# A change to a kernel

A Trainium2 kernel in raw Bass. Each change is traced through the code before it is run; then its result is given, and at the end why.

## The inputs

From the reference program:

~~~python
kernel_name = 'mk_xattn_seq_d4_seqx_r8_91b437'
~~~

The reference program's inputs, by name, type and shape:

~~~text
x: float32 [32, 64, 128]
ctx_1024: float32 [32, 64, 128]
mask_SxS2_ik0: int32 [64, 64]
mask_Bx1x1xS2_if1: int32 [32, 1, 1, 64]
mask_Bx1xSxS2_ff0: float32 [32, 1, 64, 64]
L0_xattn_Wq: float32 [128, 128]
L0_xattn_bq: float32 [128]
L0_xattn_Wk: float32 [128, 128]
L0_xattn_bk: float32 [128]
L0_xattn_Wv: float32 [128, 128]
L0_xattn_bv: float32 [128]
L0_xattn_Wo: float32 [128, 128]
L0_xattn_bo: float32 [128]
L0_xattn_ln_gamma: float32 [128]
L0_xattn_ln_beta: float32 [128]
L1_xattn_self_wq: float32 [128, 128]
L1_xattn_self_bq: float32 [128]
L1_xattn_self_wk: float32 [128, 128]
L1_xattn_self_bk: float32 [128]
L1_xattn_self_wv: float32 [128, 128]
L1_xattn_self_bv: float32 [128]
L1_xattn_self_wo: float32 [128, 128]
L1_xattn_self_bo: float32 [128]
L1_xattn_cross_wq: float32 [128, 128]
L1_xattn_cross_bq: float32 [128]
L1_xattn_cross_wk: float32 [128, 128]
L1_xattn_cross_bk: float32 [128]
L1_xattn_cross_wv: float32 [128, 128]
L1_xattn_cross_bv: float32 [128]
L1_xattn_cross_wo: float32 [128, 128]
L1_xattn_cross_bo: float32 [128]
L1_xattn_ff_w1: float32 [128, 512]
L1_xattn_ff_b1: float32 [512]
L1_xattn_ff_w2: float32 [512, 128]
L1_xattn_ff_b2: float32 [128]
L1_xattn_n1_g: float32 [128]
L1_xattn_n1_b: float32 [128]
L1_xattn_n2_g: float32 [128]
L1_xattn_n2_b: float32 [128]
L1_xattn_n3_g: float32 [128]
L1_xattn_n3_b: float32 [128]
L2_xattn_Wt: float32 [128, 128]
L2_xattn_bt: float32 [128]
L2_xattn_Wv: float32 [128, 128]
L2_xattn_bv: float32 [128]
L2_xattn_Wg: float32 [128, 256]
L2_xattn_bg: float32 [128]
L2_xattn_gamma: float32 [128]
L2_xattn_beta: float32 [128]
L3_xattn_ln1_w: float32 [128]
L3_xattn_ln2_w: float32 [128]
L3_xattn_Wq: float32 [128, 1024]
L3_xattn_Wk: float32 [128, 256]
L3_xattn_Wv: float32 [128, 256]
L3_xattn_Wo: float32 [1024, 128]
L3_xattn_Wgate: float32 [128, 512]
L3_xattn_Wup: float32 [128, 512]
L3_xattn_Wdown: float32 [512, 128]
~~~

## The kernel

This version passes the check below. Parts that the changes do not touch are left out, as marked.

~~~python
from contextlib import ExitStack
import numpy as np
import concourse.bass as bass
from concourse import mybir
F32 = mybir.dt.float32
BF16 = mybir.dt.bfloat16
I32 = mybir.dt.int32
ALU = mybir.AluOpType
ACT = mybir.ActivationFunctionType
AX = mybir.AxisListType
B, S, D = 32, 64, 128
H, DH = 16, 8
GB = 4
GT = GB * S
NG = B // GB
NT = B * S // 128
TG = GT // 128
NPH = 3
NP = H // 2
FF = 512
FT = FF // 128
NKV, HD3 = 4, 64
NQ3 = H // 2
MASKED = -float(2 ** 60)
LN_EPS, RMS_EPS, Q_EPS = 1e-5, 1e-6, 1e-5
SC8 = float(DH) ** -0.5
CV = {n: i for i, n in enumerate(
    ["g0", "b0"] + [f"{k}{p}" for p in range(NPH) for k in ("bq", "bk", "bv")] + [f"b1_{i}" for i in range(FT)]
    + ["bt", "bvis", "bg", "ln1", "ln2"])}
RV = {n: i for i, n in enumerate(["bo0", "bo1", "bo2", "b2", "g1", "be1", "g2", "be2", "g3", "be3", "g4", "be4"])}
C_ID, C_E2, C_E1, C_H2, C_PAIR, C_ROPEQ, C_COS, C_SIN, C_END = 0, 128, 256, 384, 386, 394, 522, 586, 650
NK3 = NKV * HD3
S_BANK, PT_BANK, PV_BANK, A_BANK, B_BANK = (0, 1, 2), (3, 4), 5, 6, 7
S3_BANK, PT3_BANK, RING = (0, 1), 3, (6, 7, 4, 2)
def constants():
# ... lines 36 to 48 left out
    cos, sin = np.cos(ang).T.astype(np.float32), np.sin(ang).T.astype(np.float32)
    sin = np.concatenate([-sin[:HD3 // 2], sin[HD3 // 2:]], 0)
    c[:, C_ROPEQ:C_ROPEQ + 2 * S] = np.tile(np.concatenate([cos, sin], 1), (2, 1)) * np.float32(HD3 ** -0.5)
# ... lines 52 to 54 left out
def build(nc, dr, out):
    with ExitStack() as ctx:
        def sb(name, shape, dt=F32):
            return ctx.enter_context(nc.sbuf_tensor(name, shape, dt))
        def sem(name):
            return ctx.enter_context(nc.semaphore(name))
        x_all = sb("x_all", [128, NT, D])
        wide = sb("wide", [128, 2 * GB * H * S])
        q3 = wide[:, 0:4096].rearrange("p (a b m q) -> p a b m q", a=2, b=GB, m=NQ3)
        k3 = wide[:, 4096:6144].rearrange("p (a b n k) -> p a b n k", a=2, b=GB, n=NKV)
        qc = wide[:, 6144:7168].rearrange("p (a c b q) -> p a c b q", a=2, c=2, b=GB)
        xn_all = wide[:, 0:NT * D].rearrange("p (n d) -> p n d", d=D)
        ctx_t = wide[:, 2048:4096]
        r_op = wide[:, 4096:8192].rearrange("p (a b n k) -> p a b n k", a=2, b=GB, n=NP)
        blocks = sb("blocks", [128, 3584])
        v3 = blocks[:, 0:2048].rearrange("p (a b n d) -> p a b n d", a=2, b=GB, n=2)
        v_bd = blocks[:, 0:2048].rearrange("p (a b d) -> p a b d", a=2, b=GB * NP)
        l_op = blocks[:, 2048:3072].rearrange("p (a b n q) -> p a b n q", a=2, b=GB, n=2)
        k_t = blocks[:, 3072:3584].rearrange("p (a k) -> p a k", a=2)
        late = sb("late", [128, 2 * 8 * GT])
# ... lines 75 to 78 left out
        cst = sb("cst", [128, C_END])
        cv = sb("cv", [128, len(CV)])
        rv = sb("rv", [128, len(RV), D])
        idb = sb("idb", [128, 3, 128], BF16)
        ones = sb("ones", [128, 128])
        wa = sb("wa", [128, NPH, 4, 128])
        w1 = sb("w1", [128, FF])
        w2 = sb("w2", [128, FT, D])
        wl2 = sb("wl2", [128, 4, D])
        wq3 = sb("wq3", [128, H, 128])
        wk3 = sb("wk3", [128, NK3])
        wv3 = sb("wv3", [128, NKV * HD3])
        wo3 = sb("wo3", [128, 8, D])
        wg3 = sb("wg3", [128, 2, FF])
        wd3 = sb("wd3", [128, FT, D])
        mself = sb("mself", [128, S], I32)
        bself = sb("bself", [128, S], BF16)
        bcross = sb("bcross", [128, B * S], BF16)
        m3a = sb("m3a", [128, B, S], BF16)
# ... lines 98 to 165 left out
        ps = ctx.enter_context(nc.psum_tensor("ps", [128, 8, 512], F32))
        ident = cst[:, C_ID:C_ID + 128]
        A, Bk, PV = ps[:, A_BANK, :], ps[:, B_BANK, :], ps[:, PV_BANK, :]
        def col(name):
            i = CV[name]
            return cv[:, i:i + 1]
        def row(name, n=TG):
            return rv[:, RV[name], :].unsqueeze(1).to_broadcast([128, n, D])
        names = """ld_x0 ld_x ld_small ld_rv ld_w0 ld_wa ld_ctx0 ld_ctx ld_w ld_m ld_w3 cst_bf quant q_sum q_abs q_gam q_gc ones_set vz pz
            ln0_mv ln0_ve ln0_r ln0 m_bias m3_split
            pe_in act_in pe_qk dve_l dve_k dve_r pe_v dve_v pe_s dve_max pe_sm act_exp pe_pt act_pt pe_pv act_ot
            pe_ot dve_rc dve_atok pe_at act_at pe_o pool_res dve_y dve_st dve_mv dve_ve pool_r dve_yn pool_yg pool_x
            f_in f_ine f_h f_g f_o f_y f_st f_mv f_ve f_r f_yn f_yg f_x f_res
            v_sum v_mean v_pe v_evac v_half g_max g_max2 g_exp g_er g_sc g_gp g_sig g_w g_f
            g_st g_mv g_ve g_r g_yn g_yg g_x
            h_sq h_ms h_r h_n p_use d_use a_use d_kr d_q s3 s3m s3x s3e s3s s3r s3n t3 t3e pv3 pv3e
            m_sq m_ms m_r m_n m_th st_out""".split()
        sm = {n: sem(n) for n in names}
        block = ctx.enter_context(nc.Block())
        STEPS = (
            (("l_in", 3), ("md", -3), ("in", 1), ("l_text", 3), ("q0", 1), ("l_back", 2), ("q1", 1)),
            (("k", 1), ("q2", 1), ("q3", 1), ("l_gate", 3), ("q4", 1), ("m_in", -2)),
            (("mg0", -2), ("mu0", -2), ("q5", 1), ("kt", 1), ("q6", 1)),
            (("q7", 1), ("mg1", -2), ("mu1", -2), ("v", 1), ("out", -1)),
        )
        ROUNDS = range(-3, NG + 3)
        EARLY = {2: ((-3, 0),), 3: ((-3, 1),), 4: ((-3, 2),), 5: ((-3, 3),), 6: ((-2, 0),), 7: ((-2, 1),), 8: ((-2, 2), (-2, 3))}
        NEARLY = 7
        BY_ACT = ("in", "l_in", "l_text", "l_gate", "l_back", "kt", "v", "m_in")
        def step(r, u):
            return [(what, r + d) for what, d in STEPS[u] if 0 <= r + d < NG]
        order = [use for r in ROUNDS for u in range(GB) for use in step(r, u)]
        slot = {use: n for n, use in enumerate(order)}
        def filled(what, g):
            return slot[what, g] + 1
        def ring_bank(n):
            return (4, 7)[n % 2] if n < NEARLY else RING[n % len(RING)]
        def before(n):
            return max((m for m in range(n) if ring_bank(m) == ring_bank(n)), default=None)
        def bank_of(what, g):
            return ps[:, ring_bank(slot[what, g]), :]
        def released(what, g):
            mine = what in BY_ACT
            return (sm["a_use" if mine else "d_use"],
                    sum((w in BY_ACT) == mine for w, _ in order[:slot[what, g] + 1]))
        NW = NPH * NG
        NS = NPH * B
        def v_slot(u, c, h2):
            return (u % 2) * 16 + (u // 2) * 8 + 2 * c + h2
        @block.sync
        def _(eng):
            x_v = dr["x_tok"].rearrange("(n p) d -> p n d", p=128)
            wa_v = wa[:, :, :, :].rearrange("p a b c -> p (a b c)")
            eng.dma_start(wa_v[:, 0:4 * 128], dr["wa"][:, 0:4 * 128]).then_inc(sm["ld_w0"], 16)
            eng.dma_start(x_all[:, 0:TG, :], x_v[:, 0:TG, :]).then_inc(sm["ld_x0"], 16)
            eng.dma_start(ctx_t[:, 0:GT], dr["ctx_t"][:, 0:GT]).then_inc(sm["ld_ctx0"], 16)
            eng.dma_start(x_all[:, TG:NT, :], x_v[:, TG:NT, :]).then_inc(sm["ld_x"], 16)
            eng.dma_start(ctx_t[:, GT:], dr["ctx_t"][:, GT:]).then_inc(sm["ld_ctx"], 16)
            eng.dma_start(wa_v[:, 4 * 128:], dr["wa"][:, 4 * 128:]).then_inc(sm["ld_wa"], 16)
            eng.dma_start(mself[0:S, :], dr["mask_self"]).then_inc(sm["ld_m"], 16)
            eng.dma_start(mself[S:128, :], dr["mask_self"]).then_inc(sm["ld_m"], 16)
            eng.dma_start(mcross[:, :], dr["mask_cross"].partition_broadcast(128)).then_inc(sm["ld_m"], 16)
            eng.dma_start(w1[:, :], dr["w1"]).then_inc(sm["ld_w"], 16)
            eng.dma_start(w2[:, :, :], dr["w2"].rearrange("(t p) n -> p t n", p=128)).then_inc(sm["ld_w"], 16)
            eng.dma_start(wl2[:, :, :].rearrange("p a b -> p (a b)"), dr["wl2"]).then_inc(sm["ld_w"], 16)
            m3_src = dr["mask_l3"].rearrange("b q k -> q b k")
            for half in range(2):
                eng.dma_start(m3[half * S:(half + 1) * S, :, :], m3_src).then_inc(sm["ld_w3"], 16)
            eng.dma_start(ctx_tok[:, :, :], dr["ctx_tok"].rearrange("(n p) d -> p n d", p=128)).then_inc(sm["ld_w3"], 16)
            for t, n in ((wq3[:, :, :].rearrange("p a b -> p (a b)"), "wq3"),
                         (wk3[:, :], "wk3"),
                         (wv3[:, :], "wv3"), (wo3[:, :, :].rearrange("p a b -> p (a b)"), "wo3"),
                         (wg3[:, :, :].rearrange("p a b -> p (a b)"), "wg3"),
                         (wd3[:, :, :].rearrange("p a b -> p (a b)"), "wd3")):
                eng.dma_start(t, dr[n]).then_inc(sm["ld_w3"], 16)
            o_v = out.rearrange("(n p) d -> p n d", p=128)
            for g in range(NG):
                eng.wait_ge(*released("md", g))
                eng.dma_start(o_v[:, TG * g:TG * g + TG, :], x_all[:, TG * g:TG * g + TG, :])\
                   .then_inc(sm["st_out"], 16)
            eng.wait_ge(sm["st_out"], 16 * NG)
        LD_W3 = 16 * 9
        @block.tensor
        def _(pe):
            mm = nc.tensor.matmul
            pe.wait_ge(sm["ones_set"], 1)
            pe.wait_ge(sm["q_abs"], 1)
            mm(PV[:, 0:4], ones[:, :], qs[:, :], start=True, stop=True).then_inc(sm["q_sum"], 1)
            pe.wait_ge(sm["ld_small"], 32)
# ... lines 255 to 269 left out
            def kv_src(w):
                ph, g = divmod(w, NG)
                return in_t[:, w % 2, :] if ph == 1 else ctx_t[:, g * GT:g * GT + GT]
            def project_qk(w):
                ph = w // NG
                pe.wait_ge(sm["act_in"], w + 1)
                if w == 0:
                    pe.wait_ge(sm["quant"], 1)
                    pe.wait_ge(sm["ld_ctx0"], 16)
                elif w == 1:
                    pe.wait_ge(sm["ld_ctx"], 16)
                elif w == NG:
                    pe.wait_ge(sm["ld_wa"], 16)
                mm(A[:, 0:GT], wa[:, ph, 0, :], in_t[:, w % 2, :], start=True, stop=True)
                mm(A[:, GT:2 * GT], wa[:, ph, 1, :], kv_src(w), start=True, stop=True).then_inc(sm["pe_qk"], 1)
            def project_v(w):
                ph = w // NG
                pe.wait_ge(sm["dve_k"], w + 1)
                for t in range(TG):
                    ins = mm(A[:, t * 128:t * 128 + 128], kv_src(w)[:, t * 128:t * 128 + 128], wa[:, ph, 2, :],
                             start=True, stop=True)
                ins.then_inc(sm["pe_v"], 1)
# ... lines 292 to 313 left out
            def subtract_max(t):
                pe.wait_ge(sm["dve_max"], t + 1)
                mm(ps[:, S_BANK[t % 3], :], idb[:, 0, :], negm[:, t % 4, :].unsqueeze(2).to_broadcast([128, NP, S]),
                   start=False, stop=True, skip_group_check=True).then_inc(sm["pe_sm"], 1)
            def transpose_probs(t):
                pe.wait_ge(sm["act_exp"], t + 1)
                if t >= 2:
                    pe.wait_ge(sm["act_pt"], t - 1)
                for c in range(4):
                    ins = nc.tensor.transpose(ps[:, PT_BANK[t % 2], c * 128:c * 128 + 128],
                                              probs[:, t % 2, c * 128:c * 128 + 128], ident)
                ins.then_inc(sm["pe_pt"], 1)
# ... lines 326 to 339 left out
            def out_tokens(w):
                pe.wait_ge(sm["act_ot"], GB * (w + 1))
                if w >= 1:
                    pe.wait_ge(sm["dve_y"], w)
                for t in range(TG):
                    for h2 in range(2):
                        n = 2 * t + h2
                        ins = nc.tensor.transpose(Bk[:, n * 128:n * 128 + 128],
                                                  o_t[:, w % 2, t, h2, :], ident)
                ins.then_inc(sm["pe_ot"], 1)
            def out_features(w):
                pe.wait_ge(sm["dve_atok"], w + 1)
                for t in range(TG):
                    ins = nc.tensor.transpose(Bk[:, t * 128:t * 128 + 128], a_tok[:, w % 2, t, :], ident)
                ins.then_inc(sm["pe_at"], 1)
            def project_out(w):
                pe.wait_ge(sm["act_at"], w + 1)
                for t in range(TG):
                    ins = mm(Bk[:, t * 128:t * 128 + 128], a_t[:, w % 2, t * 128:t * 128 + 128], wa[:, w // NG, 3, :],
                             start=True, stop=True)
                ins.then_inc(sm["pe_o"], 1)
# ... lines 361 to 387 left out
            def mlp_in(g):
                pe.wait_ge(sm["pool_x"], NG + g + 1)
                for t in range(TG):
                    ins = nc.tensor.transpose(ps[:, PT_BANK[0], t * 128:t * 128 + 128], x_all[:, TG * g + t, :], ident)
                ins.then_inc(sm["f_in"], 1)
            def mlp_up(g):
                pe.wait_ge(sm["f_ine"], g + 1)
                if g >= 2:
                    pe.wait_ge(sm["f_g"], 2 * g - 2)
                for i in range(FT):
                    bank = ((0, 1), (2, 5))[g % 2][i // 2]
                    ins = mm(ps[:, bank, (i % 2) * GT:(i % 2) * GT + GT], w1[:, i * 128:i * 128 + 128], in_t[:, g % 2, :],
                             start=True, stop=True, skip_group_check=True)
                    if i % 2:
                        ins.then_inc(sm["f_h"], 1)
            def mlp_down(g):
                pe.wait_ge(sm["f_g"], 2 * g + 2)
                if g >= 1:
                    pe.wait_ge(sm["f_y"], g)
                for t in range(TG):
                    for i in range(FT):
                        ins = mm(ps[:, A_BANK, t * 128:t * 128 + 128], h_t[:, g % 2, i, t * 128:t * 128 + 128],
                                 w2[:, i, :], start=(i == 0), stop=(i == FT - 1), skip_group_check=True)
                ins.then_inc(sm["f_o"], 1)
# ... lines 412 to 431 left out
            def part_q(g, i):
                if i == 0:
                    pe.wait_ge(*released("in", g))
                for j in range(2):
                    ins = mm(bank_of(f"q{i}", g)[:, j * GT:j * GT + GT], wq3[:, 2 * i + j, :], hn_t[:, g % 2, 0:GT],
                             start=True, stop=True, skip_group_check=True)
                return ins
            def part_kv(what, g):
                for i in range(TG):
                    ins = mm(bank_of(what, g)[:, i * NK3:i * NK3 + NK3], hn_t[:, g % 2, GT + i * 128:GT + i * 128 + 128],
                             (wk3 if what == "k" else wv3)[:, :], start=True, stop=True, skip_group_check=True)
                return ins
            def part_out(g):
                pe.wait_ge(sm["pv3e"], GB * (g + 1))
                for t in range(TG):
                    for i in range(8):
                        ins = mm(bank_of("out", g)[:, t * 128:t * 128 + 128], a3_t[:, g % 2, i, t * 128:t * 128 + 128],
                                 wo3[:, i, :], start=(i == 0), stop=(i == 7), skip_group_check=True)
                return ins
            def part_text(g):
                pe.wait_ge(*released("l_in", g))
                return mm(bank_of("l_text", g)[:, 0:GT], wl2[:, 0, :], xl_t[:, g % 2, :], start=True, stop=True)
            def part_gate(g):
                pe.wait_ge(*released("l_text", g))
                bank = bank_of("l_gate", g)
                for b in range(GB):
                    n = g * GB + b
                    mm(bank[:, GT + b * S:GT + b * S + S], vp[:, n:n + 1].to_broadcast([128, 128]),
                       tp_t[:, g % 2, b * S:b * S + S], start=True, stop=True, skip_group_check=True)
                return mm(bank[:, 0:GT], wl2[:, 2, :], tp_t[:, g % 2, :], start=True, stop=True, skip_group_check=True)
            def part_gate_up(g, j, i):
                if (j, i) == (0, 0):
                    pe.wait_ge(*released("m_in", g))
                for c in range(2):
                    f = 2 * i + c
                    ins = mm(bank_of(("mg", "mu")[j] + str(i), g)[:, c * GT:c * GT + GT], wg3[:, j, f * 128:f * 128 + 128],
                             hm_t[:, g % 2, :], start=True, stop=True, skip_group_check=True)
                return ins
            def part_down(g):
                pe.wait_ge(*released("mu1", g))
                for t in range(TG):
                    for i in range(FT):
                        ins = mm(bank_of("md", g)[:, t * 128:t * 128 + 128], h3[:, i, t * 128:t * 128 + 128], wd3[:, i, :],
                                 start=(i == 0), stop=(i == FT - 1), skip_group_check=True)
                return ins
            def fill(what, g):
                n = slot[what, g]
                if before(n) is not None:
                    pe.wait_ge(*released(*order[before(n)]))
                elif n == 1:
                    pe.wait_ge(sm["dve_y"], NW)
# ... lines 483 to 497 left out
                    ins = part_down(g)
                else:
                    ins = part_gate_up(g, "gu".index(what[1]), int(what[2]))
                ins.then_inc(sm["p_use"], 1)
            def scores3(t):
                g, u = divmod(t, GB)
                gs = g % 2
                bank = ps[:, S3_BANK[t % 2], :]
                if u == 0:
                    pe.wait_ge(sm["d_q"], NQ3 * (g + 1))
                    pe.wait_ge(*released("kt", g))
                if t >= 2:
                    pe.wait_ge(sm["s3x"], t - 1)
                mm(bank, idb[:, 1, :], m3a[:, t, :].unsqueeze(1).to_broadcast([128, NP, S]),
                   start=True, stop=False, skip_group_check=True)
                mm(bank, idb[:, 2, :], m3b[:, t, :].unsqueeze(1).to_broadcast([128, NP, S]),
                   start=False, stop=False, skip_group_check=True)
                for a in range(2):
                    for m in range(4):
                        h, c = (m % 2) * S, (2 * a + m // 2) * 128
                        ins = mm(bank[h:h + S, c:c + 128], q3[:, gs, u, 4 * a + m, :],
                                 k3[:, gs, u, 2 * a:2 * a + 2, :], start=False, stop=True, skip_group_check=True)
                ins.then_inc(sm["s3"], 1)
            def transpose3(t):
                pe.wait_ge(sm["s3n"], t + 1)
                if t >= 1:
                    pe.wait_ge(sm["t3e"], t)
                for c in range(4):
                    ins = nc.tensor.transpose(ps[:, PT3_BANK, c * 128:c * 128 + 128],
                                              probs[:, t % 2, c * 128:c * 128 + 128], ident)
                ins.then_inc(sm["t3"], 1)
            def values3(t):
                g, u = divmod(t, GB)
                pe.wait_ge(sm["t3e"], t + 1)
                if u == 0:
                    pe.wait_ge(*released("v", g))
                if t >= 1:
                    pe.wait_ge(sm["pv3e"], t)
                for a in range(2):
                    ins = mm(PV[:, a * 256:a * 256 + 256], v3[:, g % 2, u, a, :],
                             probs_t[:, t % 2, a * 256:a * 256 + 256], start=True, stop=True, skip_group_check=True)
                ins.then_inc(sm["pv3"], 1)
            def batch_step(r, u):
                t = GB * r + u
# ... lines 542 to 576 left out
        def _(act):
            A_ = nc.scalar.activation
# ... lines 579 to 584 left out
            def evac_in(w):
                ph = w // NG
                act.wait_ge(sm["pe_in"], w + 1)
                if ph == 0:
                    ins = A_(in_t[:, w % 2, :], A[:, 0:GT], ACT.Identity, bias=col("b0"), scale=col("g0"))
                else:
                    ins = A_(in_t[:, w % 2, :], A[:, 0:GT], ACT.Copy)
                ins.then_inc(sm["act_in"], 1)
            def exps(t):
                act.wait_ge(sm["pe_sm"], t + 1)
                A_(probs[:, t % 2, :], ps[:, S_BANK[t % 3], :], ACT.Exp, scale=SC8).then_inc(sm["act_exp"], 1)
            def evac_pt(t):
                act.wait_ge(sm["pe_pt"], t + 1)
                A_(probs_t[:, t % 2, :], ps[:, PT_BANK[t % 2], :], ACT.Copy).then_inc(sm["act_pt"], 1)
            def evac_ot(t):
                w, u = divmod(t, GB)
                act.wait_ge(sm["pe_pv"], t + 1)
                c = (u % 2) * S
                A_(o_t[:, w % 2, u // 2, :, c:c + S], PV[:, u * 128:u * 128 + 128].rearrange("p (h q) -> p h q", h=2),
                   ACT.Copy).then_inc(sm["act_ot"], 1)
            def evac_at(w):
                act.wait_ge(sm["pe_at"], w + 1)
                A_(a_t[:, w % 2, :], Bk[:, 0:GT], ACT.Identity, bias=col(f"bv{w // NG}")).then_inc(sm["act_at"], 1)
# ... lines 608 to 621 left out
            def f_in(g):
                act.wait_ge(sm["f_in"], g + 1)
                A_(in_t[:, g % 2, :], ps[:, PT_BANK[0], 0:GT], ACT.Copy).then_inc(sm["f_ine"], 1)
            def l2_exp(g):
                gs = g % 2
                act.wait_ge(sm["g_max2"], g + 1)
                act.wait_ge(*released("l_gate", g))
                if g >= 2:
                    act.wait_ge(sm["g_f"], g - 1)
                for b in range(GB):
                    ins = A_(ex[:, gs, b, :], agp[:, gs, GT + b * S:GT + b * S + S], ACT.Exp, bias=agm2[:, gs, b:b + 1],
                             scale=2.0, accum_out=exs[:, gs, b:b + 1])
                ins.then_inc(sm["g_exp"], 1)
            def l2_tanh(g):
                act.wait_ge(sm["g_gp"], g + 1)
                if g >= 2:
                    act.wait_ge(sm["g_w"], g - 1)
                A_(gate[:, g % 2, :], gp[:, g % 2, :], ACT.Tanh, bias=bgh[:, :], scale=0.5).then_inc(sm["g_sig"], 1)
            def sq3(g):
                if g >= 2:
                    act.wait_ge(sm["h_n"], g - 1)
                act.wait_ge(sm["g_x"], g + 1)
                for i in range(4):
                    src = x_all[:, TG * g + i, :] if i < 2 else ctx_tok[:, TG * g + i - 2, :]
                    n = 4 * g + i
                    if n >= 2:
                        act.wait_ge(sm["h_sq"], n - 1)
                    A_(sq[:, i % 2, :], src, ACT.Square, accum_out=ss3[:, g % 2, i:i + 1]).then_inc(sm["h_sq"], 1)
            def m_sq(g):
                act.wait_ge(*released("out", g))
                if g >= 2:
                    act.wait_ge(sm["m_n"], g - 1)
                for i in range(TG):
                    n = TG * g + i
                    if n >= 2:
                        act.wait_ge(sm["m_sq"], n - 1)
                    A_(sqm[:, i % 2, :], x_all[:, n, :], ACT.Square, accum_out=ssm[:, g % 2, i:i + 1]).then_inc(sm["m_sq"], 1)
            def rms(g):
                gs = g % 2
                act.wait_ge(sm["h_r"], g + 1)
                if g >= 2:
                    act.wait_ge(sm["p_use"], filled("in", g - 2))
                for i in range(4):
                    src = x_all[:, TG * g + i, :] if i < 2 else ctx_tok[:, TG * g + i - 2, :]
                    ins = A_(hn[:, gs, i, :], src, ACT.Copy, scale=rs3[:, gs, i:i + 1])
                ins.then_inc(sm["h_n"], 1)
            def m_rms(g):
                act.wait_ge(sm["m_r"], g + 1)
                if g >= 2:
                    act.wait_ge(sm["p_use"], filled("m_in", g - 2))
                for i in range(TG):
                    ins = A_(hm[:, g % 2, i, :], x_all[:, TG * g + i, :], ACT.Copy, scale=rsm[:, g % 2, i:i + 1])
                ins.then_inc(sm["m_n"], 1)
            def read(what, g):
                bank = bank_of(what, g)
                gs = g % 2
                act.wait_ge(sm["p_use"], filled(what, g))
                if what == "in":
                    ins = A_(hn_t[:, gs, :], bank, ACT.Copy, scale=col("ln1"))
                elif what == "m_in":
                    ins = A_(hm_t[:, gs, :], bank[:, 0:GT], ACT.Copy, scale=col("ln2"))
                elif what == "l_in":
                    if g >= 2:
                        act.wait_ge(sm["g_f"], g - 1)
                    ins = A_(xl_t[:, gs, :], bank[:, 0:GT], ACT.Copy)
                elif what == "l_text":
                    ins = A_(tp_t[:, gs, :], bank[:, 0:GT], ACT.Identity, bias=col("bt"))
                elif what == "l_gate":
                    if g >= 2:
                        act.wait_ge(sm["g_gp"], g - 1)
                    ins = A_(agp[:, gs, :], bank, ACT.Copy)
                elif what == "l_back":
                    if g >= 2:
                        act.wait_ge(sm["g_yn"], g - 1)
                    ins = A_(fused[:, gs, :], bank[:, 0:GT], ACT.Copy)
                elif what == "kt":
                    for j in range(2):
                        ins = A_(k3[j * S:j * S + S, gs, :, j::2, :].rearrange("p b a k -> p a b k"),
                                 bank[j * S:j * S + S, :].rearrange("p (a b k) -> p a b k", b=GB, k=S), ACT.Copy)
                else:
                    src = bank.rearrange("p (t a j d) -> p j t a d", t=TG, a=2, j=2)
                    dst = v3[:, gs, :, :, :].rearrange("p (t i) a (j d) -> p i j t a d", i=2, j=2)
                    for j in range(2):
                        for i in range(2):
                            ins = A_(dst[j * S:j * S + S, i, j], src[i * S:i * S + S, j], ACT.Copy)
                ins.then_inc(sm["a_use"], 1)
            def m_tanh(g, i):
                act.wait_ge(sm["p_use"], filled(f"mg{i}", g))
                A_(th[i], bank_of(f"mg{i}", g), ACT.Tanh, scale=0.5).then_inc(sm["m_th"], 1)
            def exps3(t):
                act.wait_ge(sm["s3x"], t + 1)
                A_(p3[:, t % 3, :], p3[:, t % 3, :], ACT.Exp).then_inc(sm["s3e"], 1)
            def evac_t3(t):
                act.wait_ge(sm["t3"], t + 1)
                A_(probs_t[:, t % 2, :], ps[:, PT3_BANK, :], ACT.Copy).then_inc(sm["t3e"], 1)
            def evac_pv3(t):
                g, u = divmod(t, GB)
                act.wait_ge(sm["pv3"], t + 1)
                if g >= 2 and u == 0:
                    act.wait_ge(sm["p_use"], filled("out", g - 2))
                A_(a3_t[:, g % 2, :, u * S:u * S + S], PV.rearrange("p (a q) -> p a q", q=S), ACT.Copy)\
                    .then_inc(sm["pv3e"], 1)
# ... lines 724 to 779 left out
        def _(dve):
            V = nc.vector
# ... lines 782 to 806 left out
            def ln0(g):
                dve.wait_ge(sm["ld_x" if g else "ld_x0"], 16)
                if g >= 2:
                    dve.wait_ge(sm["ln0"], g - 1)
                for t in range(TG):
                    V.bn_stats(st[:, g % 2, t, :], x_all[:, TG * g + t, :]).then_inc(sm["ln0_mv"], 1)
                for t in range(TG):
                    dve.wait_ge(sm["ln0_mv"], 4 * g + 1 + t)
                    V.bn_aggr(mv[:, g % 2, t, :], st[:, g % 2, t, :]).then_inc(sm["ln0_mv"], 1)
                dve.wait_ge(sm["ln0_mv"], 4 * g + 4)
                V.tensor_scalar(veps[:, g % 2, :], mv[:, g % 2, :, 1], LN_EPS, None, ALU.add).then_inc(sm["ln0_ve"], 1)
            def ln0_norm(g):
                dve.wait_ge(sm["ln0_r"], g + 1)
                for t in range(TG):
                    ins = V.tensor_scalar(xn_all[:, TG * g + t, :], x_all[:, TG * g + t, :], mv[:, g % 2, t, 0:1],
                                          rstd[:, g % 2, t:t + 1], ALU.subtract, ALU.mult)
                ins.then_inc(sm["ln0"], 1)
            def masks():
                dve.wait_ge(sm["ld_m"], 48)
                V.tensor_scalar(bself[:, :], mself[:, :], 0.0, MASKED, ALU.is_equal, ALU.mult)
                V.tensor_scalar(bcross[:, :], mcross[:, :], 0.0, MASKED, ALU.is_equal, ALU.mult).then_inc(sm["m_bias"], 1)
            def evac_qk(w):
                ph, ws = w // NG, w % 2
                dve.wait_ge(sm["pe_qk"], w + 1)
                for j in range(2):
                    V.tensor_scalar(l_op[:, ws, :, j, :], A[:, 0:GT].rearrange("p (b q) -> p b q", q=S), col(f"bq{ph}"),
                                    cst[:, C_H2 + j:C_H2 + j + 1], ALU.add, ALU.mult)
                V.tensor_scalar(k_t[:, ws, :], A[:, GT:2 * GT], col(f"bk{ph}"), None, ALU.add).then_inc(sm["dve_k"], 1)
                dve.wait_ge(sm["dve_k"], w + 1)
                for p in range(NP):
                    ins = V.tensor_scalar(r_op[:, ws, :, p, :], k_t[:, ws, :].rearrange("p (b k) -> p b k", k=S),
                                          cst[:, C_PAIR + p:C_PAIR + p + 1], None, ALU.mult)
                ins.then_inc(sm["dve_r"], 1)
# ... lines 840 to 852 left out
            def smax(t):
                dve.wait_ge(sm["pe_s"], t + 1)
                if t >= 4:
                    dve.wait_ge(sm["pe_sm"], t - 3)
                V.tensor_reduce(negm[:, t % 4, :], ps[:, S_BANK[t % 3], :].rearrange("p (a k) -> p a k", k=S), AX.X,
                                ALU.max, negate=True).then_inc(sm["dve_max"], 1)
# ... lines 859 to 870 left out
            def layer_norm(src, n, s, gs, st=st, mv=mv, veps=veps):
                for t in range(TG):
                    V.bn_stats(st[:, gs, t, :], src(t)).then_inc(sm[s + "st"], 1)
                for t in range(TG):
                    dve.wait_ge(sm[s + "st"], TG * n + t + 1)
                    V.bn_aggr(mv[:, gs, t, :], st[:, gs, t, :]).then_inc(sm[s + "mv"], 1)
                dve.wait_ge(sm[s + "mv"], TG * n + TG)
                V.tensor_scalar(veps[:, gs, :], mv[:, gs, :, 1], LN_EPS, None, ALU.add).then_inc(sm[s + "ve"], 1)
# ... lines 879 to 892 left out
            def residual_norm(w):
                ws, n = w % 2, w - NG
                if n < 0:
                    return
                dve.wait_ge(sm["pool_r"], n + 1)
                if n >= 2:
                    dve.wait_ge(sm["pool_yg"], n - 1)
                for t in range(TG):
                    ins = V.tensor_scalar(yn[:, ws, t, :], y[:, ws, t, :], mv[:, ws, t, 0:1], rstd[:, ws, t:t + 1],
                                          ALU.subtract, ALU.mult)
                ins.then_inc(sm["dve_yn"], 1)
# ... lines 904 to 953 left out
            NL = 2 * NG
            def l2_max(g):
                gs = g % 2
                dve.wait_ge(*released("l_gate", g))
                V.tensor_reduce(agm[:, gs, :], agp[:, gs, GT:2 * GT].rearrange("p (b k) -> p b k", k=S), AX.X, ALU.max)\
                    .then_inc(sm["g_max"], 1)
                dve.wait_ge(sm["g_max"], g + 1)
                V.tensor_scalar(agm2[:, gs, :], agm[:, gs, :], -2.0, None, ALU.mult).then_inc(sm["g_max2"], 1)
            def l2_gate(g):
                gs = g % 2
                dve.wait_ge(sm["g_exp"], g + 1)
                V.reciprocal(exr[:, gs, :], exs[:, gs, :]).then_inc(sm["g_er"], 1)
                dve.wait_ge(sm["g_er"], g + 1)
                V.tensor_tensor(gvr[:, gs, :], exr[:, gs, :], gv[:, g * GB:g * GB + GB], ALU.mult)
                V.tensor_tensor(vpr[:, gs, :], exr[:, gs, :], vph[:, g * GB:g * GB + GB], ALU.mult).then_inc(sm["g_sc"], 1)
                dve.wait_ge(sm["g_sc"], g + 1)
                if g >= 2:
                    dve.wait_ge(sm["g_sig"], g - 1)
                for b in range(GB):
                    ins = V.scalar_tensor_tensor(gp[:, gs, b * S:b * S + S], ex[:, gs, b, :], gvr[:, gs, b:b + 1],
                                                 agp[:, gs, b * S:b * S + S], ALU.mult, ALU.add)
                ins.then_inc(sm["g_gp"], 1)
            def l2_fuse(g):
                gs = g % 2
                dve.wait_ge(sm["g_sig"], g + 1)
                V.scalar_tensor_tensor(wvis[:, gs, :], gate[:, gs, :], 1.0, ex[:, gs, :, :].rearrange("p b k -> p (b k)"),
                                       ALU.add, ALU.mult).then_inc(sm["g_w"], 1)
                dve.wait_ge(sm["g_w"], g + 1)
                if g >= 2:
                    dve.wait_ge(sm["p_use"], filled("l_back", g - 2))
                for b in range(GB):
                    ins = V.scalar_tensor_tensor(fus[:, gs, b * S:b * S + S], wvis[:, gs, b * S:b * S + S],
                                                 vpr[:, gs, b:b + 1], xl_t[:, gs, b * S:b * S + S], ALU.mult, ALU.add)
                ins.then_inc(sm["g_f"], 1)
            def l2_stats(g):
                dve.wait_ge(*released("l_back", g))
                layer_norm(lambda t: fused[:, g % 2, t * 128:t * 128 + 128], g, "g_", g % 2, st2, mv2, veps2)
            def l2_norm(g):
                gs = g % 2
                dve.wait_ge(sm["g_r"], g + 1)
                if g >= 2:
                    dve.wait_ge(sm["g_x"], g - 1)
                for t in range(TG):
                    ins = V.tensor_scalar(yn2[:, gs, t, :], fused[:, gs, t * 128:t * 128 + 128], mv2[:, gs, t, 0:1],
                                          rstd2[:, gs, t:t + 1], ALU.subtract, ALU.mult)
                ins.then_inc(sm["g_yn"], 1)
            def rms_mean(g):
                dve.wait_ge(sm["h_sq"], 4 * g + 4)
                V.tensor_scalar(ms3[:, g % 2, :], ss3[:, g % 2, :], 1.0 / D, RMS_EPS, ALU.mult, ALU.add)\
                    .then_inc(sm["h_ms"], 1)
            def m_rms_mean(g):
                dve.wait_ge(sm["m_sq"], TG * g + TG)
                V.tensor_scalar(msm[:, g % 2, :], ssm[:, g % 2, :], 1.0 / D, RMS_EPS, ALU.mult, ALU.add)\
                    .then_inc(sm["m_ms"], 1)
            def read_q(g, i):
                if g >= 2 and i == 0:
                    dve.wait_ge(sm["s3"], GB * (g - 1))
                tab = cst[:, C_ROPEQ:C_ROPEQ + 2 * S].rearrange("p (c q) -> p c q", c=2).unsqueeze(2)\
                    .to_broadcast([128, 2, GB, S])
                return V.tensor_tensor(qc[:, i % 2, :, :, :], bank_of(f"q{i}", g).rearrange("p (c b q) -> p c b q", c=2, b=GB),
                                       tab, ALU.mult)
            def sum_q(g, i):
                dve.wait_ge(*released(f"q{i}", g))
                V.tensor_tensor(q3[:, g % 2, :, i, :], qc[:, i % 2, 0, :, :], qc[:, i % 2, 1, :, :], ALU.add)\
                    .then_inc(sm["d_q"], 1)
            def read_k(g):
                half = HD3 // 2
                k = bank_of("k", g).rearrange("p (n d) -> p n d", d=HD3)
                kcv = kc[:, :, :].rearrange("p t (n d) -> p (t n) d", d=HD3)
                ksv = ks[:, :, :].rearrange("p t (n d) -> p (t n) d", d=HD3)
                n = TG * NKV
                V.tensor_tensor(kcv, k, cst[:, C_COS:C_COS + HD3].unsqueeze(1).to_broadcast([128, n, HD3]), ALU.mult)
                for j in range(2):
                    tab = cst[:, C_SIN + j * half:C_SIN + j * half + half].unsqueeze(1).to_broadcast([128, n, half])
                    ins = V.tensor_tensor(ksv[:, :, j * half:j * half + half], k[:, :, (1 - j) * half:(2 - j) * half], tab,
                                          ALU.mult)
                return ins
            def sum_k(g):
                dve.wait_ge(*released("k", g))
                V.tensor_tensor(kc[:, :, :], kc[:, :, :], ks[:, :, :], ALU.add).then_inc(sm["d_kr"], 1)
            def read_x(what, g):
                xs = x_all[:, TG * g:TG * g + TG, :]
                return V.tensor_tensor(xs, bank_of(what, g)[:, 0:GT].rearrange("p (t d) -> p t d", d=D), xs, ALU.add)
            def read_gate(g, i):
                dve.wait_ge(sm["m_th"], 2 * g + i + 1)
                return V.scalar_tensor_tensor(th[i], th[i], 1.0, bank_of(f"mg{i}", g), ALU.add, ALU.mult)
            def read_up(g, i):
                dve.wait_ge(*released(f"mg{i}", g))
                return V.scalar_tensor_tensor(h3[:, 2 * i:2 * i + 2, :].rearrange("p n q -> p (n q)"), th[i], 0.5,
                                              bank_of(f"mu{i}", g), ALU.mult, ALU.mult)
            def read(what, g):
                dve.wait_ge(sm["p_use"], filled(what, g))
                if what[0] == "q":
                    ins = read_q(g, int(what[1]))
                elif what == "k":
                    ins = read_k(g)
                elif what in ("out", "md"):
                    ins = read_x(what, g)
                elif what[1] == "g":
                    ins = read_gate(g, int(what[2]))
                else:
                    ins = read_up(g, int(what[2]))
                ins.then_inc(sm["d_use"], 1)
                if what == "k":
                    sum_k(g)
                elif what[0] == "q":
                    sum_q(g, int(what[1]))
            def smax3(t):
                bank = ps[:, S3_BANK[t % 2], :].rearrange("p (a k) -> p a k", k=S)
                dve.wait_ge(sm["s3"], t + 1)
                if t >= 3:
                    dve.wait_ge(sm["s3n"], t - 2)
                V.tensor_reduce(mx3[:, t % 3, :], bank, AX.X, ALU.max).then_inc(sm["s3m"], 1)
                dve.wait_ge(sm["s3m"], t + 1)
                V.tensor_tensor(p3[:, t % 3, :].rearrange("p (a k) -> p a k", k=S), bank,
                                mx3[:, t % 3, :].unsqueeze(2).to_broadcast([128, NP, S]), ALU.subtract)\
                    .then_inc(sm["s3x"], 1)
            def sum3(t):
                dve.wait_ge(sm["s3e"], t + 1)
                V.tensor_reduce(sm3[:, t % 3, :], p3[:, t % 3, :].rearrange("p (a k) -> p a k", k=S), AX.X, ALU.add)\
                    .then_inc(sm["s3s"], 1)
                dve.wait_ge(sm["s3s"], t + 1)
                V.reciprocal(rc3[:, t % 3, :], sm3[:, t % 3, :]).then_inc(sm["s3r"], 1)
            def batch_step(r, u):
                t = GB * r + u
# ... lines 1079 to 1089 left out
                        l2_fuse(r + 3)
                if u == 0 and 0 <= r + 2 < NG:
                    l2_stats(r + 2)
                if u == 0 and 0 <= r - 2 < NG:
                    m_rms_mean(r - 2)
                if u == 1 and 0 <= r + 3 < NG:
                    l2_max(r + 3)
                if u == 2 and 0 <= r + 3 < NG:
                    l2_gate(r + 3)
                if u == 2 and 0 <= r + 2 < NG:
                    rms_mean(r + 2)
            dve.wait_ge(sm["v_evac"], 2)
            V.tensor_scalar(vph[:, :], vp[:, :], 0.5, None, ALU.mult)
            V.tensor_scalar(bgh[:, :], col("bg"), 0.5, None, ALU.mult).then_inc(sm["v_half"], 1)
            dve.wait_ge(sm["v_half"], 1)
            for g in range(NG):
                gs = g % 2
                dve.wait_ge(sm["f_o"], g + 1)
                dve.wait_ge(sm["f_res"], g + 1)
                V.tensor_tensor(y[:, gs, :, :], ps[:, A_BANK, 0:GT].rearrange("p (t d) -> p t d", d=D),
                                resb[:, gs, :, :], ALU.add).then_inc(sm["f_y"], 1)
                dve.wait_ge(sm["f_y"], g + 1)
                layer_norm(lambda t: y[:, gs, t, :], g, "f_", gs)
# ... lines 1113 to 1127 left out
        def _(pool):
            P = nc.gpsimd
            def rsqrt(dst, src, n, done):
                P.tensor_tensor(dst, src, neghalf[:, 0:n], ALU.pow).then_inc(done, 1)
# ... lines 1132 to 1137 left out
            def ln0_r(g):
                pool.wait_ge(sm["ln0_ve"], g + 1)
                rsqrt(rstd[:, g % 2, :], veps[:, g % 2, :], TG, sm["ln0_r"])
# ... lines 1141 to 1153 left out
            def affine(ve, r, done_yn, yg_s, x_s, n, g, gs, gamma, beta):
                pool.wait_ge(ve, n + 1)
                rsqrt(rstd[:, gs, :], veps[:, gs, :], TG, r)
                scale_shift(done_yn, yg_s, x_s, n, g, gs, gamma, beta, yn, yg)
            def scale_shift(done_yn, yg_s, x_s, n, g, gs, gamma, beta, yn, yg):
                pool.wait_ge(done_yn, n + 1)
                P.tensor_tensor(yg[:, gs, :, :], yn[:, gs, :, :], row(gamma), ALU.mult).then_inc(yg_s, 1)
                pool.wait_ge(yg_s, n + 1)
                P.tensor_tensor(x_all[:, TG * g:TG * g + TG, :], yg[:, gs, :, :], row(beta), ALU.add).then_inc(x_s, 1)
# ... lines 1163 to 1175 left out
            def f_res(g):
                pool.wait_ge(sm["pool_x"], NG + g + 1)
                if g < 2:
                    pool.wait_ge(sm["dve_y"], NW - 1 + g)
                else:
                    pool.wait_ge(sm["f_y"], g - 1)
                P.tensor_tensor(resb[:, g % 2, :, :], x_all[:, TG * g:TG * g + TG, :], row("b2"), ALU.add)\
                    .then_inc(sm["f_res"], 1)
            def probs3(t):
                pool.wait_ge(sm["s3r"], t + 1)
                if t >= 2:
                    pool.wait_ge(sm["t3"], t - 1)
                P.tensor_tensor(probs[:, t % 2, :].rearrange("p (a k) -> p a k", k=S),
                                p3[:, t % 3, :].rearrange("p (a k) -> p a k", k=S),
                                rc3[:, t % 3, :].unsqueeze(2).to_broadcast([128, NP, S]), ALU.mult)\
                    .then_inc(sm["s3n"], 1)
            def batch_step(r, u):
                t = GB * r + u
                if u == 3 and 0 <= r + 2 < NG:
                    pool.wait_ge(sm["h_ms"], r + 3)
                    rsqrt(rs3[:, r % 2, :], ms3[:, r % 2, :], 4, sm["h_r"])
                if 0 <= t - 1 < B:
# ... lines 1198 to 1216 left out
                    batch_step(r, u)
_OUT = (B, S, D)
def kernel(**inputs):
    import concourse.bacc as bacc
    from concourse.bass_utils import run_bass_kernel_spmd as run
    def i(name):
        return np.asarray(inputs[name])
    def heads(a):
        return a.reshape(4, 2, 2, DH, -1).transpose(2, 0, 1, 3, 4).reshape(128, -1)
    def swap(a):
        return a.reshape(D, -1, 2, HD3 // 2)[:, :, ::-1].reshape(D, -1)
    def pairs(a):
        return a.reshape(D, 2, 2, 4, HD3).transpose(0, 1, 3, 2, 4).reshape(D, NQ3, 2 * HD3)
    def p_first(a, t):
        return a.reshape(t, 128, -1).transpose(1, 0, 2).reshape(128, -1)
    L1 = "L1_xattn_"
    wa = [i("L0_xattn_Wq").T, i("L0_xattn_Wk").T, i("L0_xattn_Wv").T, heads(i("L0_xattn_Wo").T)]
    cols = [i("L0_xattn_ln_gamma"), i("L0_xattn_ln_beta"), i("L0_xattn_bq"), i("L0_xattn_bk"),
            heads(i("L0_xattn_bv"))[:, 0]]
    for k in ("self", "cross"):
        wa += [i(f"{L1}{k}_wq"), i(f"{L1}{k}_wk"), i(f"{L1}{k}_wv"), heads(i(f"{L1}{k}_wo"))]
        cols += [i(f"{L1}{k}_bq"), i(f"{L1}{k}_bk"), heads(i(f"{L1}{k}_bv"))[:, 0]]
    cols += [*i(L1 + "ff_b1").reshape(FT, 128), i("L2_xattn_bt"), i("L2_xattn_bv"), i("L2_xattn_bg"),
             i("L3_xattn_ln1_w"), i("L3_xattn_ln2_w")]
    rows = [i(n) for n in ("L0_xattn_bo", L1 + "self_bo", L1 + "cross_bo", L1 + "ff_b2", L1 + "n1_g", L1 + "n1_b",
                           L1 + "n2_g", L1 + "n2_b", L1 + "n3_g", L1 + "n3_b", "L2_xattn_gamma", "L2_xattn_beta")]
    wg = i("L2_xattn_Wg")
    wq, wk = i("L3_xattn_Wq"), i("L3_xattn_Wk")
    wq3 = np.stack([pairs(wq), pairs(swap(wq))], 2)
    wo3 = pairs(i("L3_xattn_Wo").T).transpose(1, 2, 0).reshape(8 * 128, D)
    ctx = i("ctx_1024").reshape(B * S, D)
    arrays = {
        "x_tok": i("x").reshape(B * S, D), "ctx_tok": ctx, "ctx_t": ctx.T,
        "cst": constants(), "cv": np.stack(cols, 1), "rv": np.stack(rows).reshape(1, -1),
        "wa": np.concatenate(wa, 1), "w1": i(L1 + "ff_w1"), "w2": i(L1 + "ff_w2"),
        "wl2": np.concatenate([i("L2_xattn_Wt").T, i("L2_xattn_Wv").T, wg[:, :D].T, wg[:, D:].T], 1),
        "wq3": wq3.reshape(D, -1), "wk3": wk, "wv3": i("L3_xattn_Wv"), "wo3": p_first(wo3, 8),
        "wg3": np.concatenate([i("L3_xattn_Wgate"), i("L3_xattn_Wup")], 1), "wd3": p_first(i("L3_xattn_Wdown"), FT),
# ... lines 1255 to 1259 left out
    dram = {n: nc.dram_tensor("in_" + n, a.shape, mybir.dt.from_np(a.dtype), kind="ExternalInput").ap()
            for n, a in arrays.items()}
    out = nc.dram_tensor("result", (B * S, D), F32, kind="ExternalOutput").ap()
# ... lines 1263 to 1266 left out
~~~

## The check

Each version is built for the chip and then run in the instruction-level simulator with its race detector on. The run must end, and the outputs must be finite and agree with the reference within bounds. A version can fail by a data race, a semaphore race, a deadlock, NaN or inf, wrong values, a read of memory that it has not written, or a refusal by the build. The simulator fills memory that was never written with NaN and refuses most reads of bytes that still belong to an earlier tile.

## Change 1, to the kernel above

~~~diff
--- before.py
+++ after.py
@@ -62,7 +62,7 @@
         wide = sb("wide", [128, 2 * GB * H * S])
         q3 = wide[:, 0:4096].rearrange("p (a b m q) -> p a b m q", a=2, b=GB, m=NQ3)
         k3 = wide[:, 4096:6144].rearrange("p (a b n k) -> p a b n k", a=2, b=GB, n=NKV)
-        qc = wide[:, 6144:7168].rearrange("p (a c b q) -> p a c b q", a=2, c=2, b=GB)
+        qs3 = sb("qs3", [128, 2, GB, NQ3 // 2, S])
         xn_all = wide[:, 0:NT * D].rearrange("p (n d) -> p n d", d=D)
         ctx_t = wide[:, 2048:4096]
         r_op = wide[:, 4096:8192].rearrange("p (a b n k) -> p a b n k", a=2, b=GB, n=NP)
@@ -85,7 +85,7 @@
         w1 = sb("w1", [128, FF])
         w2 = sb("w2", [128, FT, D])
         wl2 = sb("wl2", [128, 4, D])
-        wq3 = sb("wq3", [128, H, 128])
+        wq3 = sb("wq3", [128, NQ3, 128])
         wk3 = sb("wk3", [128, NK3])
         wv3 = sb("wv3", [128, NKV * HD3])
         wo3 = sb("wo3", [128, 8, D])
@@ -178,20 +178,20 @@
             f_in f_ine f_h f_g f_o f_y f_st f_mv f_ve f_r f_yn f_yg f_x f_res
             v_sum v_mean v_pe v_evac v_half g_max g_max2 g_exp g_er g_sc g_gp g_sig g_w g_f
             g_st g_mv g_ve g_r g_yn g_yg g_x
-            h_sq h_ms h_r h_n p_use d_use a_use d_kr d_q s3 s3m s3x s3e s3s s3r s3n t3 t3e pv3 pv3e
+            h_sq h_ms h_r h_n p_use d_use a_use d_kr d_q d_sw0 d_sw1 d_qp s3 s3m s3x s3e s3s s3r s3n t3 t3e pv3 pv3e
             m_sq m_ms m_r m_n m_th st_out""".split()
         sm = {n: sem(n) for n in names}
         block = ctx.enter_context(nc.Block())
         STEPS = (
             (("l_in", 3), ("md", -3), ("in", 1), ("l_text", 3), ("q0", 1), ("l_back", 2), ("q1", 1)),
-            (("k", 1), ("q2", 1), ("q3", 1), ("l_gate", 3), ("q4", 1), ("m_in", -2)),
-            (("mg0", -2), ("mu0", -2), ("q5", 1), ("kt", 1), ("q6", 1)),
-            (("q7", 1), ("mg1", -2), ("mu1", -2), ("v", 1), ("out", -1)),
+            (("k", 1), ("q2", 1), ("l_gate", 3), ("q3", 1), ("m_in", -2)),
+            (("mg0", -2), ("mu0", -2), ("kt", 1)),
+            (("mg1", -2), ("mu1", -2), ("v", 1), ("out", -1)),
         )
         ROUNDS = range(-3, NG + 3)
         EARLY = {2: ((-3, 0),), 3: ((-3, 1),), 4: ((-3, 2),), 5: ((-3, 3),), 6: ((-2, 0),), 7: ((-2, 1),), 8: ((-2, 2), (-2, 3))}
         NEARLY = 7
-        BY_ACT = ("in", "l_in", "l_text", "l_gate", "l_back", "kt", "v", "m_in")
+        BY_ACT = ("q0", "q1", "q2", "q3", "in", "l_in", "l_text", "l_gate", "l_back", "kt", "v", "m_in")
         def step(r, u):
             return [(what, r + d) for what, d in STEPS[u] if 0 <= r + d < NG]
         order = [use for r in ROUNDS for u in range(GB) for use in step(r, u)]
@@ -239,10 +239,24 @@
                          (wd3[:, :, :].rearrange("p a b -> p (a b)"), "wd3")):
                 eng.dma_start(t, dr[n]).then_inc(sm["ld_w3"], 16)
             o_v = out.rearrange("(n p) d -> p n d", p=128)
-            for g in range(NG):
-                eng.wait_ge(*released("md", g))
-                eng.dma_start(o_v[:, TG * g:TG * g + TG, :], x_all[:, TG * g:TG * g + TG, :])\
-                   .then_inc(sm["st_out"], 16)
+            half = HD3 // 2
+            for r in range(-1, NG + 3):
+                if 0 <= r - 3 < NG:
+                    g = r - 3
+                    eng.wait_ge(*released("md", g))
+                    eng.dma_start(o_v[:, TG * g:TG * g + TG, :], x_all[:, TG * g:TG * g + TG, :])\
+                       .then_inc(sm["st_out"], 16)
+                g = r + 1
+                if g < NG:
+                    for i in range(2):
+                        eng.wait_ge(*released(f"q{2 * i + 1}", g))
+                        if g >= 1:
+                            eng.wait_ge(sm["d_q"], 2 * g + i - 1)
+                        m = slice(4 * i, 4 * i + 4)
+                        for p in range(0, 128, half):
+                            q = p + half if p // half % 2 == 0 else p - half
+                            eng.dma_start(qs3[p:p + half, i, :, :, :], q3[q:q + half, g % 2, :, m, :])\
+                               .then_inc(sm[f"d_sw{i}"], 16)
             eng.wait_ge(sm["st_out"], 16 * NG)
         LD_W3 = 16 * 9
         @block.tensor
@@ -504,7 +518,7 @@
                 gs = g % 2
                 bank = ps[:, S3_BANK[t % 2], :]
                 if u == 0:
-                    pe.wait_ge(sm["d_q"], NQ3 * (g + 1))
+                    pe.wait_ge(sm["d_q"], 2 * (g + 1))
                     pe.wait_ge(*released("kt", g))
                 if t >= 2:
                     pe.wait_ge(sm["s3x"], t - 1)
@@ -678,6 +692,12 @@
                 act.wait_ge(sm["p_use"], filled(what, g))
                 if what == "in":
                     ins = A_(hn_t[:, gs, :], bank, ACT.Copy, scale=col("ln1"))
+                elif what[0] == "q":
+                    i = int(what[1])
+                    if g >= 2 and i == 0:
+                        act.wait_ge(sm["s3"], GB * (g - 1))
+                    ins = A_(q3[:, gs, :, 2 * i:2 * i + 2, :].rearrange("p b m q -> p m b q"),
+                             bank.rearrange("p (m b q) -> p m b q", m=2, b=GB), ACT.Copy)
                 elif what == "m_in":
                     ins = A_(hm_t[:, gs, :], bank[:, 0:GT], ACT.Copy, scale=col("ln2"))
                 elif what == "l_in":
@@ -1005,17 +1025,15 @@
                 dve.wait_ge(sm["m_sq"], TG * g + TG)
                 V.tensor_scalar(msm[:, g % 2, :], ssm[:, g % 2, :], 1.0 / D, RMS_EPS, ALU.mult, ALU.add)\
                     .then_inc(sm["m_ms"], 1)
-            def read_q(g, i):
-                if g >= 2 and i == 0:
-                    dve.wait_ge(sm["s3"], GB * (g - 1))
-                tab = cst[:, C_ROPEQ:C_ROPEQ + 2 * S].rearrange("p (c q) -> p c q", c=2).unsqueeze(2)\
-                    .to_broadcast([128, 2, GB, S])
-                return V.tensor_tensor(qc[:, i % 2, :, :, :], bank_of(f"q{i}", g).rearrange("p (c b q) -> p c b q", c=2, b=GB),
-                                       tab, ALU.mult)
-            def sum_q(g, i):
-                dve.wait_ge(*released(f"q{i}", g))
-                V.tensor_tensor(q3[:, g % 2, :, i, :], qc[:, i % 2, 0, :, :], qc[:, i % 2, 1, :, :], ALU.add)\
-                    .then_inc(sm["d_q"], 1)
+            def rotate_q(g, i):
+                q = q3[:, g % 2, :, 4 * i:4 * i + 4, :]
+                cos, sin = (cst[:, C_ROPEQ + j * S:C_ROPEQ + j * S + S].unsqueeze(1).unsqueeze(1)
+                            .to_broadcast([128, GB, NQ3 // 2, S]) for j in range(2))
+                dve.wait_ge(sm[f"d_sw{i}"], 64 * (g + 1))
+                V.tensor_tensor(q, q, cos, ALU.mult)
+                V.tensor_tensor(qs3[:, i, :, :, :], qs3[:, i, :, :, :], sin, ALU.mult).then_inc(sm["d_qp"], 1)
+                dve.wait_ge(sm["d_qp"], 2 * g + i + 1)
+                V.tensor_tensor(q, q, qs3[:, i, :, :, :], ALU.add).then_inc(sm["d_q"], 1)
             def read_k(g):
                 half = HD3 // 2
                 k = bank_of("k", g).rearrange("p (n d) -> p n d", d=HD3)
@@ -1043,9 +1061,7 @@
                                               bank_of(f"mu{i}", g), ALU.mult, ALU.mult)
             def read(what, g):
                 dve.wait_ge(sm["p_use"], filled(what, g))
-                if what[0] == "q":
-                    ins = read_q(g, int(what[1]))
-                elif what == "k":
+                if what == "k":
                     ins = read_k(g)
                 elif what in ("out", "md"):
                     ins = read_x(what, g)
@@ -1056,8 +1072,6 @@
                 ins.then_inc(sm["d_use"], 1)
                 if what == "k":
                     sum_k(g)
-                elif what[0] == "q":
-                    sum_q(g, int(what[1]))
             def smax3(t):
                 bank = ps[:, S3_BANK[t % 2], :].rearrange("p (a k) -> p a k", k=S)
                 dve.wait_ge(sm["s3"], t + 1)
@@ -1096,6 +1110,8 @@
                     l2_max(r + 3)
                 if u == 2 and 0 <= r + 3 < NG:
                     l2_gate(r + 3)
+                if u >= 2 and 0 <= r + 1 < NG:
+                    rotate_q(r + 1, u - 2)
                 if u == 2 and 0 <= r + 2 < NG:
                     rms_mean(r + 2)
             dve.wait_ge(sm["v_evac"], 2)
@@ -1223,8 +1239,6 @@
         return np.asarray(inputs[name])
     def heads(a):
         return a.reshape(4, 2, 2, DH, -1).transpose(2, 0, 1, 3, 4).reshape(128, -1)
-    def swap(a):
-        return a.reshape(D, -1, 2, HD3 // 2)[:, :, ::-1].reshape(D, -1)
     def pairs(a):
         return a.reshape(D, 2, 2, 4, HD3).transpose(0, 1, 3, 2, 4).reshape(D, NQ3, 2 * HD3)
     def p_first(a, t):
@@ -1242,7 +1256,7 @@
                            L1 + "n2_g", L1 + "n2_b", L1 + "n3_g", L1 + "n3_b", "L2_xattn_gamma", "L2_xattn_beta")]
     wg = i("L2_xattn_Wg")
     wq, wk = i("L3_xattn_Wq"), i("L3_xattn_Wk")
-    wq3 = np.stack([pairs(wq), pairs(swap(wq))], 2)
+    wq3 = pairs(wq)
     wo3 = pairs(i("L3_xattn_Wo").T).transpose(1, 2, 0).reshape(8 * 128, D)
     ctx = i("ctx_1024").reshape(B * S, D)
     arrays = {
~~~

### Trace

1. The hunks in order.
   - `qc`, a view of `wide[:, 6144:7168]`, goes. `qs3`, [128, 2, 4, 4, 64] F32, arrives as its own SBUF tensor.
   - `wq3` shrinks from 16 to 8 blocks of 128.
   - Semaphores `d_sw0`, `d_sw1`, `d_qp` are added.
   - `STEPS` keeps q0..q3 and loses q4..q7; `BY_ACT` gains q0..q3.
   - The sync block interleaves stores with four SBUF-to-SBUF copies per half of q.
   - `scores3` waits for `2 * (g + 1)` on `d_q`.
   - ScalarE `read` gains a q branch that writes `q3`.
   - VectorE loses `read_q`/`sum_q` and gains `rotate_q`, called at u = 2 and 3.
   - The host drops `swap`; `wq3 = pairs(wq)`.

2. Space. `qs3` takes 2·4·4·64·4 = 8192 bytes per partition and `wq3` gives back 4096, so growth is 4 KiB. The total cannot be formed, since the tensor list is partly left out.

3. Weights and projection. `pairs(wq)` is [128, 8, 128], and `wq3.reshape(D, -1)` gives 1024 columns, matching the [128, 8·128] destination. `part_q` is unchanged: `wq3[:, 2 * i + j, :]` with i = 0..3, j = 0..1 indexes 0..7, which are now plain pair indices m. Each fill covers 2·256 = 512 columns, one bank. Index 7 is the last, so it stays in bounds.

4. Evacuation. The bank is viewed as `p (m b q)` with m=2, b=4, q=64. The destination `q3[:, gs, :, 2 * i:2 * i + 2, :]`, rearranged to m b q, has the same shape: three free dims, fp32, PSUM source on ScalarE, all legal. Fill q0 writes m 0..1, and q3 writes m 6..7.

5. Does the first write to `q3` hit live older data? `q3` overlays `xn_all` (columns 0..2047) and `ctx_t` (2048..4095). ScalarE first waits `p_use >= filled("q0", 0)`. The q0 fill follows all layer-0/1 matmuls on TensorE, and the Trainium skill's TensorE page states that matmuls start and end in program order. The fill also waits for `released("in", 0)`, whose input passes through `h_n`, `h_r` and `h_ms`, so the earlier VectorE and GpSimd work also lies upstream. No stale reader is left.

6. Reuse of `q3`. For g = 2, i = 0, ScalarE waits `s3 >= 4`, meaning scores for batches 0..3, the whole group 0. Those scores waited for `d_q >= 2`, which follows `d_sw0` and `d_sw1` at 64. Hence the old copies, rotations and scores are all finished. For g = 7 the wait is 24, the end of group 5. Could ScalarE stall on it for ever? q0 of g = r+1 waits for batch 4r-1, whose scores need only `s3x >= 4r-2`, work of the previous round. The TensorE issue position in `batch_step` is left out; the removed VectorE read used the same threshold in the same step.

7. Ring order. Rounds -3 and -2 contribute 3 + 4 = 7 slots: l_in, l_text, l_gate; then l_in, l_text, l_back, l_gate. Neither holds a q, so `NEARLY = 7` still holds. A full round now has 7 + 5 + 3 + 4 = 19 uses. Each fill from the steady ring waits for the one four slots earlier: q2 for q0 (ScalarE), q3 for q1, m_in for k (VectorE), mg0 for q2, kt for q3, mu1 for mg0, v for mu0. Every releaser sits in the same or an earlier step. `released` takes both semaphore and count from `BY_ACT`, so the move to `a_use` is consistent. The loops in `batch_step` and the dispatch in `fill` are partly left out.

8. Copies. For i = 0 sync waits `released("q1", g)`, and `slice(0, 4)` is exactly what q0 and q1 wrote. For i = 1 it waits for q3 and takes 4..7. With p = 0, 32, 64, 96 the source starts are 32, 0, 96, 64, swapping halves inside each 64-row head. Both sides are [32, 4, 4, 64], with partitions in dim 0. All 128 partitions of each `qs3` half are written before use.

9. Can `d_sw` be met by the wrong increments? Four copies add 64 per group and half. `rotate_q` waits `64 * (g + 1)`: 64 at g = 0, 320 at g = 4, 512 at g = 7. The DMA page warns that two transfers in flight sharing a semaphore can satisfy an intermediate count. Here the wait needs every increment of the four, and the next four on that semaphore are gated by `d_q >= 2 * g + i - 1`: for g = 1, i = 0 that is 1, the end of rotation (0, 0); for i = 1 it is 2, rotation (0, 1). So different groups never mix. The same gate protects `qs3` from being overwritten.

10. Do concurrent touches of one `q3` group overlap? While half 0 is being copied, ScalarE may write m 4..7; while half 1 is copied, VectorE may rotate m 0..3. Per batch these are columns 0..255 and 256..511 of a 512 stride, so the bytes are disjoint. TensorE meanwhile reads the other `gs`.

11. Rotation. The operands are [128, 4, 4, 64], all SBUF fp32 starting at partition 0; the tables have zero steps in b and m. The in-place product has identical input and output patterns. `d_qp` rises after the second product and the add waits `2 * g + i + 1`: 1, 2, ..., 16. The first product precedes the second on VectorE, whose queue is strict FIFO, and the Trainium skill's VectorE page has the next operation start only after the pipe drains. That orders both products before the add.

12. Values. The tables hold cos and signed sin, [-sin; sin], both scaled by `HD3 ** -0.5` and tiled twice over the partitions. The result is q·cos + swapped(q)·sin, equal to the former product with swapped weight columns. `d_q` rises twice per group, so `2 * (g + 1)` means both halves are ready.

13. Could sync, VectorE and ScalarE form a cycle? At round r sync first waits for `md` of r-3, which VectorE reads at (r, 0); then for q1 from ScalarE at (r, 0), then for q3 at (r, 1). VectorE blocks on the copies only at (r, 2) and (r, 3). The `d_q` gates refer to round r-1. At r = -1 there is no store and no `d_q` gate; at r = 3 `md` 0 is stored before group 4 is copied; at r = 6 group 7 is copied; r = 7..10 only store, and `md` 7 comes at r = 10. Eight stores meet `16 * NG`. `scores3` of group r+1 belongs to the next round, after the rotation at (r, 3).

14. Weighing. The riskiest new access is the SBUF-to-SBUF copy between the ScalarE write and the in-place VectorE rotation. It is closed before by `eng.wait_ge(*released(f"q{2 * i + 1}", g))` and after by `dve.wait_ge(sm[f"d_sw{i}"], 64 * (g + 1))`. What remains is the unseen parts of `batch_step` and the SBUF total. The printed lines forecast a pass.

Verdict before the run: it passes the check (chance of passing: 85 in 100).

### Result

The version passed the check.

## Why change 1 passed

A near version failed with a semaphore race:

~~~text
SemaphoreRace: DVE (I-7361) waits for semaphore $201 d_sw >= 64, which can be met by SP (I-74) (incremented it to 16), SP (I-75) (incremented it to 32), SP (I-76) (incremented it to 48), SP (I-77) (incremented it to 64) and also by SP (I-79) (incremented it to 80), SP (I-80) (incremented it to 96), SP (I-81) (incremented it to 112), SP (I-82) (incremented it to 128): on hardware the wait may pass after either.
~~~

From that version to this one:

~~~diff
--- before.py
+++ after.py
@@ -179,5 +179,5 @@
             v_sum v_mean v_pe v_evac v_half g_max g_max2 g_exp g_er g_sc g_gp g_sig g_w g_f
             g_st g_mv g_ve g_r g_yn g_yg g_x
-            h_sq h_ms h_r h_n p_use d_use a_use d_kr d_q d_sw d_qp s3 s3m s3x s3e s3s s3r s3n t3 t3e pv3 pv3e
+            h_sq h_ms h_r h_n p_use d_use a_use d_kr d_q d_sw0 d_sw1 d_qp s3 s3m s3x s3e s3s s3r s3n t3 t3e pv3 pv3e
             m_sq m_ms m_r m_n m_th st_out""".split()
         sm = {n: sem(n) for n in names}
@@ -257,5 +257,5 @@
                             q = p + half if p // half % 2 == 0 else p - half
                             eng.dma_start(qs3[p:p + half, i, :, :, :], q3[q:q + half, g % 2, :, m, :])\
-                               .then_inc(sm["d_sw"], 16)
+                               .then_inc(sm[f"d_sw{i}"], 16)
             eng.wait_ge(sm["st_out"], 16 * NG)
         LD_W3 = 16 * 9
@@ -1030,5 +1030,5 @@
                 cos, sin = (cst[:, C_ROPEQ + j * S:C_ROPEQ + j * S + S].unsqueeze(1).unsqueeze(1)
                             .to_broadcast([128, GB, NQ3 // 2, S]) for j in range(2))
-                dve.wait_ge(sm["d_sw"], 64 * (2 * g + i + 1))
+                dve.wait_ge(sm[f"d_sw{i}"], 64 * (g + 1))
                 V.tensor_tensor(q, q, cos, ALU.mult)
                 V.tensor_tensor(qs3[:, i, :, :, :], qs3[:, i, :, :, :], sin, ALU.mult).then_inc(sm["d_qp"], 1)
~~~

The riskiest place is the wait in `rotate_q` on copies that sync issues in two batches of four. After the half-0 copies, sync waits only for `released("q3", 0)`, so in group 0 it may start half 1 while half 0 is still landing.

The near version counted all eight on one semaphore. Its message shows it: `d_sw >= 64` could be met by I-74 to I-77 and also by I-79 to I-82. Their counts, 16 to 64 and 80 to 128, are the first eight increments of `d_sw`, so they are halves 0 and 1 of group 0. The wait could pass with half 0 of `qs3` not fully landed.

`then_inc(sm[f"d_sw{i}"], 16)` with `64 * (g + 1)` separates them. Each semaphore gets 4 × 16 = 64 per group. The next four on the same one wait for `d_q >= 2 * g + i - 1`: at g = 1 that is 1 for half 0 and 2 for half 1, the end of that half's rotation in group 0. No other group's copies can fill the count.

The rule is in the message, and the Trainium skill's DMA page agrees: DMAs in flight together that share a semaphore can meet an intermediate count before the earlier one has landed. Whether the near version would read stale bytes on a chip: not run.

The trace in hindsight. The forecast was right, and step 9 decided it: "the next four on that semaphore are gated by" the `d_q` wait, with values 1 and 2 at g = 1. It did not spell out that the two halves themselves overlap in group 0, which is why two names are needed.

Step 11 reaches a true conclusion, but the reason behind "That orders both products before the add" is false where it rests on the drain: the VectorE page calls the drain a start-to-start gap, not a data-visibility fence. The `d_qp` wait covers the second product, which carries the increment, and with it the first, which precedes it on VectorE, whose queue is strict FIFO.

Steps 6 and 7 left `batch_step` and `fill` open and step 2 the space total; the pass settles these for the build and simulator.

To carry over. When a change moves work to several DMAs, check for each wait whether copies of another batch may be in flight on the same semaphore. If nothing orders the batches and a wait is for an intermediate count, each needs its own, with reuse ordered after the consumer's wait or after the increments that it counted.
